# A change to a kernel

A Trainium2 kernel in raw Bass. Each change is traced through the code before it is run; then its result is given, and at the end why.

## The inputs

From the reference program:

~~~python
kernel_name = 'mk_gnn_resnorm_d1_gnn_r8_3df9fb'
_drawn_inputs = setup_inputs
def setup_inputs(seed: int=0):
    np.random.seed(seed)
    _w = jnp.asarray
    def _rec_inputs():
        import jax
        import jax.numpy as jnp
        _gk = jax.random.key(seed)
        x = -0.0006008 + 1.001 * jax.random.normal(jax.random.fold_in(_gk, 1), (6250, 128), jnp.float32)
        src = jax.random.randint(jax.random.fold_in(_gk, 2), (100000,), 0, 6250, jnp.int32)
        dst = jax.random.randint(jax.random.fold_in(_gk, 3), (100000,), 0, 6250, jnp.int32)
        _o = jnp.argsort(dst, stable=True)
        src = src[_o]
        dst = dst[_o]
        edge_attr_128 = 0.000167468 + 1.0002 * jax.random.normal(jax.random.fold_in(_gk, 11), (100000, 128), jnp.float32)
        return (x, src, dst, edge_attr_128)
    x, src, dst, edge_attr_128 = _rec_inputs()
    def _L0_gnn_setup():
        import jax, jax.numpy as jnp
        import numpy as np
        N_NODES = 2500
        N_EDGES = 40000
        D = 128
        LN_EPS = 1e-05
        key = jax.random.key(seed)
        k1, k2, k3, k4 = jax.random.split(key, 4)
        x = jax.random.normal(k1, (N_NODES, D), dtype=jnp.float32)
        edge_index = jax.random.randint(k2, (2, N_EDGES), 0, N_NODES, dtype=jnp.int64)
        edge_attr = jax.random.normal(k3, (N_EDGES, D), dtype=jnp.float32)
        W = jax.random.normal(k4, (3 * D, D), dtype=jnp.float32) / np.sqrt(3 * D)
        b = jnp.zeros((D,), dtype=jnp.float32)
        gamma = jnp.ones((D,), dtype=jnp.float32)
        beta = jnp.zeros((D,), dtype=jnp.float32)
        return {'x': x, 'edge_index': edge_index, 'edge_attr': edge_attr, 'W': W, 'b': b, 'gamma': gamma, 'beta': beta}
    _L0_gnn_all = _L0_gnn_setup()
    _L0_gnn_in = {k: v for k, v in _L0_gnn_all.items() if k in ('W', 'b', 'gamma', 'beta')}
    del _L0_gnn_all
    return {'x': x, 'src': src, 'dst': dst, 'edge_attr_128': edge_attr_128, 'L0_gnn_W': _L0_gnn_in['W'], 'L0_gnn_b': _L0_gnn_in['b'], 'L0_gnn_gamma': _L0_gnn_in['gamma'], 'L0_gnn_beta': _L0_gnn_in['beta']}
def setup_inputs(seed=0):
    import zlib
    import numpy as np
    out = dict(_drawn_inputs(seed))
    spreads = {'L0_gnn_b': (0.0, 0.1), 'L0_gnn_gamma': (1.0, 0.2), 'L0_gnn_beta': (0.0, 0.1)}
    factors = {}
    for name, (base, spread) in spreads.items():
        noise = np.random.default_rng([zlib.crc32(name.encode()), seed]).standard_normal(out[name].shape)
        drawn = base * np.exp(spread * noise) if base else spread * noise
        out[name] = jnp.asarray(drawn.astype(out[name].dtype))
    for name, factor in factors.items():
        out[name] = (out[name] * factor).astype(out[name].dtype)
    return out
~~~

## The kernel

This version passes the check below. Parts that the changes do not touch are left out, as marked.

~~~python
import concourse.bass as bass
from concourse import mybir
from contextlib import ExitStack
F32 = mybir.dt.float32
BF16 = mybir.dt.bfloat16
I32 = mybir.dt.int32
ALU = mybir.AluOpType
ACT = mybir.ActivationFunctionType
AX = mybir.AxisListType
P = 128
D = 128
LN_EPS = 1e-5
COLS = 8
# ... lines 14 to 16 left out
RING = 4
UNIT = 256
UJ = UNIT // P
SJ = 2 * UJ
AHEAD = 3
LEAD = 22
HS_RING = 8
FETCH = 4
# ... lines 25 to 31 left out
def bass_gnn_resnorm(nc, x, src, dst, edge, W, b, gamma, beta, out):
    N = x.shape[0]
    E = src.shape[0]
    NB = -(-N // P)
    N_LAST = N - (NB - 1) * P
    NG = -(-E // GE)
    OVER = NG * GE - E
    C = NG * COLS
    BK = NB + 1
    NR = NG + 1
    NQ = -(-NB // 4)
    FUSED = 2 * NG - LEAD
    NLIST = 512
    W_MAX = NB * P - WN
    LEAST = -(-(E - NB * (UNIT - 1)) // UNIT)
    FIRST_FULL = (LEAD - 8) // 2
    IDLE = -(4 * FIRST_FULL - 4 - NB * (UNIT - 1) // UNIT)
    SHIFT = UNIT // 2
# ... lines 50 to 52 left out
    STAGED = 2 * STEPS - FUSED - FETCH
    LOOPED = -(-(FUSED + max(FETCH, STAGED)) // PAIRS) * PAIRS
# ... lines 55 to 60 left out
    assert OVER % 4 == 0 and OVER <= HALF and NG == 98 and LEAD % 2 == 0
    assert (FUSED + FETCH) % 2 == 0 and STAGED >= 2 and FUSED + STAGED <= LOOPED and C % DC == 0 and DU * DV >= BK
    tabB = nc.dram_tensor("tabB", (NB * P, 3 * D), BF16)
    near = nc.dram_tensor("near", (NG, GE), BF16)
    rows = nc.dram_tensor("rows", (E + BK * UNIT + NB // 2 * SHIFT + 2 * GE, ROW), F32)
# ... lines 66 to 73 left out
    with ctx:
# ... lines 75 to 80 left out
        bank = [ctx.enter_context(nc.psum_tensor(f"bank{i}", [P, 512], F32)) for i in range(8)]
# ... lines 82 to 84 left out
        iota_blk = sb("iota_blk", [P, BK], BF16)
# ... lines 86 to 88 left out
        before = sb("before", [P, P], BF16)
# ... lines 90 to 119 left out
        cnt = sb("cnt", [NR, BK])
        cum = sb("cum", [NR, BK])
        room_of = sb("room_of", [P, BK])
        r_ent = sb("r_ent", [P, 4])
        end_at = sb("end_at", [P, BK])
        front = sb("front", [P, BK])
        base = sb("base", [P, BK])
        start = sb("start", [P, BK])
        pad_at = sb("pad_at", [P, BK])
        pad_i = sb("pad_i", [1, BK], I32)
        full_i = sb("full_i", [1, BK], I32)
# ... lines 131 to 134 left out
        blk_i, off_i = pair_i[:, :, 0:2], pair_i[:, :, 2:4]
# ... lines 136 to 140 left out
        SUMS, TABA, HS, PRE = NB * ROW, NB * 3 * D // 2, HS_RING // 2 * SJ * ROW, 2 * SJ * D
# ... lines 142 to 146 left out
        hs_low = [hs_room[:, k * SJ * ROW:(k + 1) * SJ * ROW].rearrange("p (j c) -> p j c", j=SJ) for k in range(HS_RING // 2)]
        pre_room = room[:, SUMS + TABA + HS:SUMS + TABA + HS + PRE]
        pre = [pre_room[:, k * SJ * D:(k + 1) * SJ * D].rearrange("p (j d) -> p j d", j=SJ) for k in range(2)]
        selT_room = room[:, SUMS + TABA + HS + PRE:SUMS + TABA + HS + PRE + 512].bitcast(BF16)
        selT = [selT_room[:, k * SJ * P:(k + 1) * SJ * P] for k in range(2)]
# ... lines 152 to 161 left out
        fl_i = small[0:NR, 2 * NB:2 * NB + 2 * BK].bitcast(I32).rearrange("p (v b) -> p v b", v=2)
        at0 = 2 * NB + 2 * BK
# ... lines 164 to 169 left out
        reached = small[:, at1:at1 + 4 * BK].rearrange("p (c b) -> p c b", c=4)
        at2 = at1 + 4 * BK
        only = small[:, at2:at2 + 4 * NB].rearrange("p (c b) -> p c b", c=4)
# ... lines 173 to 202 left out
        turn = sb("turn", [P, 2 * HALF + GE + RING * COLS * BK // 2])
        eT = [turn[:, h * HALF:(h + 1) * HALF] for h in range(2)]
        hot_dT = [turn[:, 2 * HALF + h * HALF:2 * HALF + (h + 1) * HALF].bitcast(BF16) for h in range(2)]
        hot_room = turn[:, 2 * HALF + GE:2 * HALF + GE + RING * COLS * BK // 2].bitcast(BF16)
        hot = [hot_room[:, k * COLS * BK:(k + 1) * COLS * BK].rearrange("p (j b) -> p j b", j=COLS) for k in range(RING)]
# ... lines 208 to 210 left out
        prod = sb("prod", [P, COLS, BK])
# ... lines 212 to 216 left out
        sel_more = sb("sel_more", [P, SJ * P])
        sel_flat = [late[:, k * SJ * P:(k + 1) * SJ * P] for k in range(RING)] + [sel_more[:]]
        sel = [r.rearrange("p (j n) -> p j n", j=SJ) for r in sel_flat]
        sel_top = [r.bitcast(BF16).rearrange("p (j n h) -> p j n h", j=SJ, h=2)[:, :, :, 1] for r in sel_flat]
        MSG = RING * SJ * P
        msg_room = late[:, MSG:MSG + 2 * SJ * ROW].rearrange("p (k j c) -> p k j c", k=2, j=SJ)
        JUNK = MSG + 2 * SJ * ROW
        junk_room = late[:, JUNK:JUNK + 2 * SJ * D]
        MORE_HS = JUNK + 2 * SJ * D
        hs_high = [late[:, MORE_HS + k * SJ * ROW:MORE_HS + (k + 1) * SJ * ROW].rearrange("p (j c) -> p j c", j=SJ) for k in range(HS_RING // 2)]
        hs = hs_low + hs_high
        assert MORE_HS + HS_RING // 2 * SJ * ROW <= NB * P
        junk = [junk_room[:, k * SJ * D:(k + 1) * SJ * D].rearrange("p (j d) -> p j d", j=SJ) for k in range(2)]
# ... lines 230 to 234 left out
        SCALES = MORE_HS + HS_RING // 2 * SJ * ROW
        ssq, std, rstd = [late[:, SCALES + 2 * SJ * k:SCALES + 2 * SJ * (k + 1)].rearrange("p (v j) -> p v j", v=2) for k in range(3)]
        assert SCALES + 6 * SJ <= NB * P
# ... lines 238 to 250 left out
        E_BANK, H_BANK, T_BANK, A_BANK, O_BANK = 1, 2, 4, 5, 7
        ranks_early = bank[0][:, 0:BK]
        ranks_ps = bank[T_BANK][:, 384:384 + BK]
        turned = bank[T_BANK][:].bitcast(BF16)[:, 0:SJ * P]
        iota_ps = bank[T_BANK][:, 256:256 + P]
# ... lines 256 to 330 left out
        h_done = sem("edges_multiplied")
        rank_mm = sem("ranks_summed")
# ... lines 333 to 336 left out
        st_ready = sem("rows_staged")
# ... lines 338 to 341 left out
        hs_ready = sems("hs_loaded", HS_RING)
        n_sel = sem("selectors_made")
        n_selT = sem("selectors_turned")
        n_selTc = sem("selT_copied")
# ... lines 346 to 369 left out
        assert 2 * RANKS_AT <= LEAD and A_AT + NQ <= LEAD - 2 and LIST_AT + 10 <= LEAD - FETCH and FOLD_AT < LIST_AT
        U0 = 5
        U1 = (NG - 1) // RING - 1
        def below(n, d, lim):
            return isinstance(n, int) and n + d < lim
        def group_trips(eng, step):
            for g in range(RING * U0):
                step(g, g % RING, g // RING)
            with eng.Fori(U0, U1) as u:
                for k in range(RING):
                    step(u * RING + k, k, u)
            for g in range(RING * U1, NG):
                step(g, g % RING, g // RING)
        def every_group(step):
            for g in range(NG):
                step(g, g % RING, g // RING)
# ... lines 386 to 391 stand in the diff
                step(s, s % HS_RING, s // HS_RING * 2, s // HS_RING, lambda lag, s=s: s + lag >= 0)
            with eng.Fori(1, whole) as i:
                for c in range(HS_RING):
                    step(i * HS_RING + c, c, i * 2, i, lambda lag: True)
            for s in range(whole * HS_RING, FUSED):
                step(s, s % HS_RING, s // HS_RING * 2, s // HS_RING, lambda lag: True)
        def drain_trips(eng, n_trips, step):
            first = LOOPED // PAIRS
            for s in range(FUSED, LOOPED):
                step(s, s % HS_RING, s // HS_RING * 2, None, lambda lag: True)
            with eng.Fori(first, n_trips + (first - 1)) as i:
# ... lines 403 to 406 left out
        HS_TURN = FUSED + FETCH
        hs_first = [next(m for m in range(HS_TURN, HS_TURN + PAIRS) if m % PAIRS == k) for k in range(PAIRS)]
        hs_base = [len(range(k, HS_TURN, HS_RING)) - hs_first[k] // PAIRS for k in range(PAIRS)]
        def hs_at(s, c, q, r, lag):
            if isinstance(s, int):
                m = s + lag
                if m < HS_TURN:
                    return m % HS_RING, m // HS_RING + 1
# ... lines 415 to 418 left out
            return (c + lag) % HS_RING, r + ((c + lag) // HS_RING + 1)
        def hs_free(s, lag, drained):
            ring = PAIRS if drained else HS_RING
            return None if below(s, lag, ring) else s + (lag - ring + 1)
        def o_at(s, c, lag):
            return (s + lag) % 2 if isinstance(s, int) else (c + lag) % 2
        SEL_RING = RING + 1
        SEL_TURN = (FUSED - 2) // (RING * SEL_RING) * (RING * SEL_RING)
# ... lines 427 to 433 left out
        def groups_without_window(eng):
            wide = eng.alloc_register("wide_groups")
# ... lines 436 to 439 left out
        def entry(eng, regs, table, s, top):
            eng.load(regs, table[0:1, bass.ds(s, 1), :].rearrange("o s v -> o (s v)"))
            return [eng.snap(r, min_val=0, max_val=top) for r in regs]
        def slot(c, lag):
            return (c + lag) % RING
        block = ctx.enter_context(nc.Block())
        @block.sync
        def _(sp):
# ... lines 448 to 455 left out
            def load_edges(g, k):
                last = isinstance(g, int) and g == NG - 1
# ... lines 458 to 470 left out
            def fill_pad(bk):
                n = UNIT + SHIFT if bk % 2 == 0 and bk < NB - 1 else UNIT
                at = sp.value_load(pad_i[0:1, bk:bk + 1], min_val=0, max_val=E + NB * UNIT + NB // 2 * SHIFT)
                sp.dma_start(rows_ap[bass.ds(at, n), :].rearrange("(p j) c -> p j c", j=n // P),
# ... lines 475 to 477 left out
            regs = [sp.alloc_register(f"sp_off{v}") for v in range(2)]
            def landed(k, u):
                sp.wait_ge(st_free[k], (u + 1) * 16 * COLS)
            def load_pair(s, c, q, r, drained=False):
                kk, _ = hs_at(s, c, q, r, FETCH)
                at = entry(sp, regs, off_i, s + FETCH, E + NB * UNIT + NB // 2 * SHIFT)
# ... lines 484 to 486 left out
                for v in range(2):
                    sp.dma_start(hs[kk][:, v * UJ:(v + 1) * UJ, :],
                                 rows_ap[bass.ds(at[v], UNIT), :].rearrange("(p j) c -> p j c", j=UJ)).then_inc(hs_ready[kk], 16)
            with sp.If_eq(groups_without_window(sp), 0):
                def load_near(g, k):
                    sp.dma_start(near_bc[:, k, :], near.ap()[bass.ds(g, 1), :].rearrange("o e -> (o e)").partition_broadcast(P)).then_inc(n_ready[k], 16)
                def load_window(g, k):
                    for h in range(2):
                        at = sp.value_load(w_i[0:1, bass.ds(h * NG + g, 1)], min_val=0, max_val=3 * W_MAX)
                        sp.dma_start(win[0:WR, k, h, :], tabB_parts[bass.ds(at, WR), :]).then_inc(w_ready[k], 16)
# ... lines 497 to 503 left out
                def step(g, k, u):
                    if not (isinstance(g, int) and g + AHEAD >= NG):
                        kk = slot(k, AHEAD)
# ... lines 507 to 509 left out
                        if not below(g, 0, 1):
                            sp.wait_ge(hdt_made, g)
                            sp.wait_ge(h_done, 2 * g)
# ... lines 513 to 519 left out
                    for h in range(2):
# ... lines 521 to 529 left out
                        if s + FETCH == HS_RING // 2:
# ... lines 531 to 533 left out
                every_group(step)
            with sp.Else():
# ... lines 536 to 538 left out
                def step(g, k, u):
                    if not (isinstance(g, int) and g + AHEAD >= NG):
                        if not below(g, 0, 1):
                            sp.wait_ge(e_turned, 2 * g)
                        load_edges(g + AHEAD, slot(k, AHEAD))
# ... lines 544 to 553 left out
            def step(s, c, q, r, on):
                if isinstance(s, int) and FUSED <= s < FUSED + STAGED:
# ... lines 556 to 574 left out
        def _(pool):
# ... lines 576 to 581 left out
            nc.gpsimd.iota(iota_blk[:], [[1, BK]], base=0, channel_multiplier=0,
                           allow_small_or_imprecise_dtypes=True).then_inc(s_iota, 1)
            nc.gpsimd.iota(iota_list[:], [[1, NLIST]], base=0, channel_multiplier=0,
                           allow_small_or_imprecise_dtypes=True).then_inc(s_iota, 1)
            nc.gpsimd.memset(eps128[:], D * LN_EPS).then_inc(s_iota, 1)
            nc.gpsimd.memset(eps[:], LN_EPS).then_inc(s_iota, 1)
            nc.gpsimd.memset(fill[:], 0.0).then_inc(s_zero, 1)
            nc.gpsimd.memset(more[:], 1.0).then_inc(s_zero, 1)
            nc.gpsimd.memset(front[:, 0:BK:2], 0.0).then_inc(s_iota, 1)
            nc.gpsimd.memset(front[:, 1:BK:2], float(SHIFT)).then_inc(s_iota, 1)
            pool.wait_ge(s_zero, 3)
            nc.gpsimd.memset(from_u[:, :, 0, :], 1.0).then_inc(s_iota, 1)
            nc.gpsimd.memset(fill[:, :, D:ROW], -1.0).then_inc(s_iota, 1)
# ... lines 595 to 614 stand in the diff
                pool.wait_ge(s_alo, NQ)
                def gather_b(g, k):
                    pool.wait_ge(dsti_ready, g + 1)
                    if not below(g, 0, RING):
                        pool.wait_ge(st_ready, 2 * (g - RING) + 2)
                    settle()
                    for j in range(COLS):
                        nc.gpsimd.indirect_dma_start(b_rows[:, k, j, :], None, tabB.ap(),
                                                     bass.IndirectOffsetOnAxis(dst_idx[:, k, j:j + 1], 0)).then_inc(b_ready[k], 16)
                def step(g, k, u):
                    if not (isinstance(g, int) and g + 2 >= NG):
                        gather_b(g + 2, (k + 2) % RING)
                    scatter(g, k)
# ... lines 628 to 635 left out
        def _(pe):
# ... lines 637 to 701 left out
            def sum_counts():
                pe.wait_ge(s_cnt_r, 1)
                pe.matmul(bank[T_BANK][0:NR, 0:BK], upto[0:NR, 0:NR], cnt[:], start=True, stop=True).then_inc(s_cum, 1)
# ... lines 705 to 731 left out
            def ranks(g, k):
                pe.wait_ge(hot_made, g + 1)
                if not below(g, 0, 1):
                    pe.wait_ge(rank_read, g)
                    for j in range(COLS):
                        pe.matmul(ranks_early, not_before[:], hot[slot(k, -1)][:, j, :], start=False, stop=False, skip_group_check=True)
# ... lines 738 to 740 left out
            def ranks_from_base(g, k):
                pe.wait_ge(hot_made, g + 1)
                pe.wait_ge(rank_read, g)
                if g == RANKS_AT:
                    pe.wait_ge(s_rbase, 1)
                    pe.wait_ge(s_iota_ps, 1)
                pe.matmul(ranks_ps, ident[0:NG, g:g + 1].to_broadcast([NG, P]), cum[0:NG, :], start=True, stop=False, skip_group_check=True)
                for j in range(COLS):
                    mm = pe.matmul(ranks_ps, before[:], hot[k][:, j, :], start=False, stop=(j == COLS - 1), skip_group_check=True)
                mm.then_inc(rank_mm, 1)
            def turn_edges(g, k, u, h):
                if h == 0:
                    pe.wait_ge(e_ready[k], u * 16 + 16)
                if not below(2 * g + h, 0, 1):
                    pe.wait_ge(eT_ready, 2 * g + h)
                for t in range(4):
                    j = 4 * h + t
                    mm = pe.transpose(bank[E_BANK][:, t * P:(t + 1) * P], e_sb[:, k, j * D:(j + 1) * D], ident[:])
                mm.then_inc(e_turned, 1)
# ... lines 760 to 801 left out
            regs = [pe.alloc_register(f"pe_blk{v}") for v in range(2)]
            def sum_tile(s, c, jj, fused=False):
                kk, o = sel_at(s, c, -2, fused), o_ps[o_at(s, c, -2)]
                if jj == 0:
                    pe.wait_ge(n_msg, s - 1)
                    if not below(s, -3, 1):
                        pe.wait_ge(n_run, 2 * (s - 3))
                mm = pe.matmul(o[:, jj // UJ, :], sel[kk][:, jj, :], msg_room[:, o_at(s, c, -2), jj, :],
                               start=(jj % UJ == 0), stop=(jj % UJ == UJ - 1))
                if jj == SJ - 1:
                    mm.then_inc(n_o, 1)
            def sum_pair(s, c):
                for jj in range(SJ):
                    sum_tile(s, c, jj)
            def turn_selectors(s, c, fused=False):
                pe.wait_ge(n_sel, s + 2)
                if not below(s, 1, 1):
                    pe.wait_ge(n_selTc, s + 1)
                for j in range(SJ):
                    mm = pe.transpose(turned[:, j * P:(j + 1) * P], sel_top[sel_at(s, c, 1, fused)][:, j, :], ident_bf[:])
                mm.then_inc(n_selT, 1)
            def select_tile(s, c, at, jj):
                b2 = (c + 1) % 2
                if jj == 0:
                    pe.wait_ge(n_selTc, s + 2)
                    if not below(s, 1, 2):
                        pe.wait_ge(n_pre, s)
                for part in range(3):
                    mm = pe.matmul(bank[A_BANK + b2][:, jj * D:(jj + 1) * D], selT[b2][:, jj * P:(jj + 1) * P],
                                   tabA[:, bass.ds(at[jj // UJ], 1), part, :], start=(part == 0), stop=(part == 2))
                if jj == SJ - 1:
                    mm.then_inc(n_a, 1)
            def select_a(s, c, at):
                for jj in range(SJ):
                    select_tile(s, c, at, jj)
            with pe.If_eq(groups_without_window(pe), 0):
                def first_edges(h):
                    turn_edges(0, 0, 0, h)
# ... lines 840 to 843 left out
                def edges_times_w(g, k, h):
                    if not below(g, 0, 1):
                        pe.wait_ge(eT_ready, 2 * g + h + 1)
                        pe.wait_ge(st_ready, 2 * g + h - 1)
                        for t in range(4):
                            pe.matmul(bank[H_BANK + h][:, t * D:(t + 1) * D], eT[h][:, t * P:(t + 1) * P], wc[:, 2, :], start=(t == 0), stop=False,
                                      skip_group_check=True)
                    if h == 0:
                        pe.wait_ge(hdt_made, g + 1)
                        pe.wait_ge(w_ready[k], g // RING * 32 + 32)
                    for t in range(4):
                        pick_t = hot_dT[k % 2][0:WR, (4 * h + t) * P:(4 * h + t + 1) * P]
                        mm = pe.matmul(bank[H_BANK + h][:, t * D:(t + 1) * D], pick_t, win[0:WR, k, h, :], start=False, stop=(t == 3),
# ... lines 857 to 863 stand in the diff
                            if below(s, 0, 0):
                                pe.wait_ge(s_list, 1)
                                pe.wait_ge(s_alo, NQ)
                            at = entry(pe, regs, blk_i, s + 1, NB - 1)
                        summing, selecting = not below(s, -2, 0), not below(s, 1, 0)
                        if g > 0:
                            turn_edges(g, k, u, h)
                        elif h == 0:
                            first_edges(0)
                            first_edges(1)
                        t = 2 * g + h
                        if A_AT < t <= A_AT + NQ:
                            a_minus_high(t - A_AT - 1)
                        if summing:
                            for jj in range(SJ):
                                sum_tile(s, c, jj, True)
                        if selecting:
                            pe.wait_ge(n_sel, s + 2)
                        if h == 0 and g + 1 < RANKS_AT:
                            ranks(g + 1, slot(k, 1))
                        elif h == 0 and g + 1 < NG:
                            ranks_from_base(g + 1, slot(k, 1))
                        if selecting:
                            turn_selectors(s, c, True)
                        edges_times_w(g, k, h)
                        if selecting:
                            select_a(s, c, at)
# ... lines 891 to 910 left out
                every_group(step)
            with pe.Else():
# ... lines 913 to 929 left out
                def step(g, k, u):
                    for h in range(2):
                        turn_edges(g, k, u, h)
                        if h == 0 and not (isinstance(g, int) and g == NG - 1):
                            ranks(g + 1, slot(k, 1))
# ... lines 935 to 937 left out
                        else:
                            pe.wait_ge(st_ready, 2 * g + h - 1)
# ... lines 940 to 942 left out
                        mm.then_inc(h_done, 1)
                group_trips(pe, step)
                def step(s, c, q, r, on):
                    if on(1):
                        at = entry(pe, regs, blk_i, s + 1, NB - 1)
                    if on(-2):
                        sum_pair(s, c)
                    if on(1):
                        turn_selectors(s, c)
                        select_a(s, c, at)
                pe.wait_ge(s_list, 1)
                pair_trips(pe, step)
            pe.wait_ge(st_ready, 2 * NG)
            def step(s, c, q, r, on):
                if on(1):
                    at = entry(pe, regs, blk_i, s + 1, NB - 1)
                    turn_selectors(s, c)
                if on(-2):
                    sum_pair(s, c)
                if on(1):
                    select_a(s, c, at)
# ... lines 964 to 975 left out
        def _(act):
# ... lines 977 to 1006 left out
            def number_rows(g, k, u):
                if not below(g, 0, RING):
                    act.wait_ge(st_free[k], u * 16 * COLS)
                nc.scalar.copy(stage[:, k, :, D], lo_f[:, bass.ds(g * COLS, COLS)]).then_inc(lo_ready, 1)
            def copy_edges(g, h):
                act.wait_ge(e_turned, 2 * g + h + 1)
                if not below(g, 0, 1):
                    act.wait_ge(h_done, 2 * g + h - 1)
                nc.scalar.copy(eT[h], bank[E_BANK][:]).then_inc(eT_ready, 1)
            def stage_rows(g, k, h):
                act.wait_ge(h_done, 2 * g + h + 1)
                nc.scalar.copy(stage[:, k, 4 * h:4 * h + 4, 0:D],
                               bank[H_BANK + h][:].rearrange("p (t d) -> p t d", t=4)).then_inc(st_ready, 1)
# ... lines 1020 to 1034 left out
            def copy_selT(s, c):
                b2 = (c + 1) % 2
                act.wait_ge(n_selT, s + 2)
                if not below(s, 1, 2):
                    act.wait_ge(n_a, s)
                nc.scalar.copy(selT[b2], turned).then_inc(n_selTc, 1)
            def squares(s, c):
                b2 = c % 2
                act.wait_ge(n_pre, s + 1)
                if not below(s, 0, 2):
                    act.wait_ge(n_rs, s - 1)
                for j in range(SJ):
                    a = nc.scalar.activation(junk[b2][:, j, :], pre[b2][:, j, :], ACT.Square, accum_out=ssq[:, b2, j:j + 1])
                a.then_inc(n_ssq, 1)
            def roots(s, c):
                b2 = c % 2
                act.wait_ge(n_ssq, s + 1)
# ... lines 1052 to 1058 stand in the diff
                        t = 2 * g + h
                        if A_AT < t <= A_AT + NQ:
                            a_mid(t - A_AT - 1)
                        if h == 1:
                            number_rows(g, k, u)
                        if not below(s, 1, 0):
                            copy_selT(s, c)
                        if not below(s, 0, 0):
                            squares(s, c)
                        if h == 0 and not below(g, 0, 1):
                            stage_rows(g - 1, slot(k, -1), 1)
                        if h == 1:
                            stage_rows(g, k, 0)
                        if not below(s, 0, 0):
                            roots(s, c)
                        if A_AT < t <= A_AT + NQ:
                            a_low(t - A_AT - 1)
# ... lines 1076 to 1082 stand in the diff
                    a_mid(q)
                    a_low(q)
                def step(g, k, u):
                    for h in range(2):
                        copy_edges(g, h)
                    number_rows(g, k, u)
                group_trips(act, step)
                def step(s, c, q, r, on):
                    if on(1):
                        copy_selT(s, c)
                    if on(0):
                        squares(s, c)
                        roots(s, c)
                pair_trips(act, step)
            def step(s, c, q, r, on):
                if on(1):
                    copy_selT(s, c)
                if on(0):
                    squares(s, c)
                    roots(s, c)
# ... lines 1103 to 1121 left out
        def _(dve):
# ... lines 1123 to 1205 left out
            halves = idx_f[:, 1, :].rearrange("g (h e) -> g h e", h=2)
            nc.vector.tensor_reduce(w_high[:], halves, AX.X, ALU.max)
            link(nc.vector.tensor_reduce(w_low[:], halves, AX.X, ALU.min))
# ... lines 1209 to 1232 left out
            link(nc.vector.scalar_tensor_tensor(room_of[:], bank[3][:, 0:BK], float(UNIT), front[:], ALU.add, ALU.add))
# ... lines 1234 to 1240 left out
            def block_onehot(g, k, numbers):
                if not below(g, 0, RING):
                    dve.wait_ge(rank_mm, g - 2)
                nc.vector.tensor_tensor(hot[k], numbers.unsqueeze(1).to_broadcast([P, COLS, BK]),
                                        hi_bf[:, bass.ds(g * COLS, COLS)].unsqueeze(2).to_broadcast([P, COLS, BK]),
                                        ALU.is_equal).then_inc(hot_made, 1)
            block_onehot(0, 0, iota_blk[:])
            block_onehot(1, 1, iota_blk[:])
# ... lines 1249 to 1271 left out
            def read_counts():
                link(nc.vector.memset(cnt[:], 0.0))
                dve.wait_ge(s_cnt, 1)
                nc.vector.tensor_copy(cnt[0:NG, :], bank[T_BANK][0:NG, 0:BK]).then_inc(s_cnt_r, 1)
# ... lines 1276 to 1291 left out
            def list_rows():
                dve.wait_ge(s_cum, 1)
                link(nc.vector.tensor_copy(cum[:], bank[T_BANK][0:NR, 0:BK]))
# ... lines 1295 to 1334 left out
            def list_entries():
                nc.vector.tensor_scalar(pad_at[:], end_at[:], float(-UNIT), None, ALU.add)
                nc.vector.memset(reached[:, :, NB:BK], 0.0)
# ... lines 1338 to 1342 left out
                link(nc.vector.tensor_tensor(only, reached[:, :, 0:NB], reached[:, :, 1:BK], ALU.subtract))
# ... lines 1344 to 1347 left out
            def list_tables():
                dve.wait_ge(s_l4, 1)
                nc.vector.tensor_copy(blk_i, bank[T_BANK][0:1, :].rearrange("o (s v) -> o s v", v=2))
# ... lines 1351 to 1357 left out
            def rank_products(g, k, counted):
                dve.wait_ge(rank_mm, g + 1)
                if not below(g, 0, 1):
                    dve.wait_ge(rank_sum, g)
                nc.vector.tensor_tensor(prod[:], hot[k], counted.unsqueeze(1).to_broadcast([P, COLS, BK]), ALU.mult).then_inc(rank_read, 1)
            def rank_sums(g):
                dve.wait_ge(rank_read, g + 1)
                if not below(g, 0, 1):
                    dve.wait_ge(pos_ready, g)
                nc.vector.tensor_reduce(rank_f[:], prod[:], AX.X, ALU.add).then_inc(rank_sum, 1)
            def positions(g, k, u):
                dve.wait_ge(rank_sum, g + 1)
                if not below(g, 0, RING):
                    dve.wait_ge(st_free[k], u * 16 * COLS)
                nc.vector.tensor_tensor(pos_idx[:, k, :], rank_f[:], dup[:, bass.ds(g * COLS, COLS)], ALU.add).then_inc(pos_ready, 1)
            regs = [dve.alloc_register(f"dve_blk{v}") for v in range(2)]
            def add_run(s, c, at, v):
                if v == 0:
                    dve.wait_ge(n_o, s - 2)
                if not (v == 0 and below(s, -3, 1)):
                    dve.wait_ge(n_run, 2 * (s - 3) + v)
                yb = sums[:, bass.ds(at[v], 1), :].squeeze(1)
                nc.vector.tensor_tensor(yb, yb, o_ps[o_at(s, c, -3)][:, v, :], ALU.add).then_inc(n_run, 1)
            def add_pair(s, c, q, r):
                b2, kk = c % 2, hs_at(s, c, q, r, 0)[0]
                dve.wait_ge(n_a, s + 1)
                if not below(s, 0, 2):
                    dve.wait_ge(n_ssq, s - 1)
                    dve.wait_ge(n_msg, s - 1)
                nc.vector.tensor_tensor(pre[b2], bank[A_BANK + b2][:].rearrange("p (j d) -> p j d", j=SJ),
                                        hs[kk][:, :, 0:D], ALU.add).then_inc(n_pre, 1)
            def root_inverse(s, c):
                b2 = (c - 1) % 2
                dve.wait_ge(n_std, s)
                if not below(s, -1, 2):
                    dve.wait_ge(n_msg, s - 2)
                nc.vector.reciprocal(rstd[:, b2, :], std[:, b2, :]).then_inc(n_rs, 1)
            def messages(s, c):
                b2 = (c - 1) % 2
                dve.wait_ge(n_rs, s)
                if not below(s, -1, 2):
                    dve.wait_ge(n_o, s - 2)
                for j in range(SJ):
                    a = nc.vector.scalar_tensor_tensor(msg_room[:, b2, j, 0:D], pre[b2][:, j, :], rstd[:, b2, j:j + 1],
                                                       floor[:], ALU.mult, ALU.max)
                a.then_inc(n_msg, 1)
            def selectors(s, c, q, r, numbers, fused=False):
                kk, hk, free = sel_at(s, c, 2, fused), hs_at(s, c, q, r, 2), sel_free(s, 2, fused)
                dve.wait_ge(hs_ready[hk[0]], hk[1] * 32)
                if free is not None:
                    dve.wait_ge(n_o, free)
                nc.vector.tensor_tensor(sel[kk], numbers.unsqueeze(1).to_broadcast([P, SJ, P]),
                                        hs[hk[0]][:, :, D].unsqueeze(2).to_broadcast([P, SJ, P]), ALU.is_equal).then_inc(n_sel, 1)
            after_setup = chain[0]
            dve.wait_ge(s_wi, 1)
            with dve.If_eq(groups_without_window(dve), 0):
                def dst_selectors(g, k, u):
                    dve.wait_ge(n_ready[k], u * 16 + 16)
                    if not below(g, 0, 2):
                        dve.wait_ge(h_done, 2 * g - 2)
                    nc.vector.tensor_scalar(hot_dT[k % 2], near_bc[:, k, :], third[:], None, ALU.is_equal).then_inc(hdt_made, 1)
                rank_products(0, 0, ranks_early)
# ... lines 1420 to 1426 stand in the diff
                        s, c, q, r = pair_of(g, h)
                        if not below(s, -3, 0):
                            at = entry(dve, regs, blk_i, s - 3, NB - 1)
                            add_run(s, c, at, 0)
                        if not below(s, -1, 0):
                            root_inverse(s, c)
                        if not below(s, -3, 0):
                            add_run(s, c, at, 1)
                        if not below(s, -1, 0):
                            messages(s, c)
                        if not below(s, 0, 0):
                            add_pair(s, c, q, r)
                        if h == 0:
                            if not last:
                                dst_selectors(g + 1, k1, u1)
                        elif not last:
                            rank_sums(g + 1)
                        if not below(s, 1, 0):
                            dve.wait_ge(n_selTc, s + 2)
                        if h == 0 and not last:
                            rank_products(g + 1, k1, ranks_early if g + 1 < RANKS_AT else ranks_ps)
                        if h == 0 and g + 2 < NG:
                            block_onehot(g + 2, slot(k, 2), iota_ps[:, 0:BK] if 2 * g > LIST_AT + 8 else iota_blk[:])
                        if s + 2 == 0:
                            dve.wait_ge(s_am, NQ)
                        if not below(s, 2, 0):
                            selectors(s, c, q, r, iota_ps, True)
                        if h == 1 and not last:
                            positions(g + 1, k1, u1)
# ... lines 1456 to 1473 left out
                    if 2 * g == LIST_AT:
                        list_rows()
                    if 2 * g == LIST_AT + 2:
                        list_places()
                    if 2 * g == LIST_AT + 4:
                        list_groups()
                    if 2 * g == LIST_AT + 6:
                        list_entries()
                    if 2 * g == LIST_AT + 8:
                        list_tables()
                        dve.wait_ge(s_list, 1)
# ... lines 1485 to 1490 stand in the diff
                for q in range(4):
                    dve.wait_ge(s_tab[q], 16 * (NQ // 4 + (q < NQ % 4)))
                for h in range(2):
                    o = dst_i.rearrange("p (g j) -> p j g", j=COLS)[:, 4 * h:4 * h + 4, :]
                    a = nc.vector.tensor_copy(o, bank[2 + h][:, 0:4 * NG].rearrange("p (j g) -> p j g", j=4))
                a.then_inc(s_col, 1)
                dve.wait_ge(s_col, 2)
                def dst_numbers(g, k):
                    nc.vector.tensor_copy(dst_idx[:, k, :], dst_i[:, bass.ds(g * COLS, COLS)]).then_inc(dsti_ready, 1)
                dst_numbers(0, 0)
                dst_numbers(1, 1)
# ... lines 1502 to 1518 left out
                rank_products(0, 0, ranks_early)
                rank_sums(0)
                positions(0, 0, 0)
                def step(g, k, u):
                    last = isinstance(g, int) and g == NG - 1
                    k1, u1 = slot(k, 1), u + (k + 1) // RING
                    if not (isinstance(g, int) and g + 2 >= NG):
                        block_onehot(g + 2, slot(k, 2), iota_blk[:])
                    if not last:
                        rank_products(g + 1, k1, ranks_early)
                        rank_sums(g + 1)
                        positions(g + 1, k1, u1)
                    if not (isinstance(g, int) and g + 2 >= NG):
# ... lines 1532 to 1536 left out
                    for h in range(2):
                        dve.wait_ge(h_done, 2 * g + h + 1)
                        parts = b_part[:, k, 4 * h:4 * h + 4, :, :]
                        if not (h == 0 and below(g, 0, 1)):
                            dve.wait_ge(st_ready, 2 * g + h)
# ... lines 1542 to 1545 left out
                        nc.vector.tensor_tensor(stage[:, k, 4 * h:4 * h + 4, 0:D],
                                                bank[H_BANK + h][:].rearrange("p (t d) -> p t d", t=4),
                                                b_whole, ALU.add).then_inc(st_ready, 1)
# ... lines 1549 to 1553 left out
                def step(s, c, q, r, on):
                    if on(-3):
                        at = entry(dve, regs, blk_i, s - 3, NB - 1)
                        add_run(s, c, at, 0)
                    if on(-1):
                        root_inverse(s, c)
                    if on(-3):
                        add_run(s, c, at, 1)
                    if on(-1):
                        messages(s, c)
                    if on(0):
                        add_pair(s, c, q, r)
                    if on(2):
                        selectors(s, c, q, r, iota_row[:])
                pair_trips(dve, step)
            def step(s, c, q, r, on):
                if on(-3):
                    at = entry(dve, regs, blk_i, s - 3, NB - 1)
                if on(0):
                    add_pair(s, c, q, r)
                if on(-3):
                    add_run(s, c, at, 0)
                if on(-1):
                    root_inverse(s, c)
                if on(-3):
                    add_run(s, c, at, 1)
                if on(-1):
                    messages(s, c)
                if on(2):
                    selectors(s, c, q, r, iota_row[:])
# ... lines 1584 to 1631 left out
~~~

## The check

Each version is built for the chip and then run in the instruction-level simulator with its race detector on. The run must end, and the outputs must be finite and agree with the reference within bounds. A version can fail by a data race, a semaphore race, a deadlock, NaN or inf, wrong values, a read of memory that it has not written, or a refusal by the build. The simulator fills memory that was never written with NaN and refuses most reads of bytes that still belong to an earlier tile.

## Change 1, to the kernel above

~~~diff
--- before.py
+++ after.py
@@ -386,6 +386,9 @@
         def pair_of(g, h):
             s = 2 * g + h - LEAD
             return s, s % HS_RING, s // HS_RING * 2, s // HS_RING
+        def pair_at(s):
+            return s, s % HS_RING, s // HS_RING * 2, s // HS_RING
+        BY_GROUP = LEAD // 2
         def pair_trips(eng, step):
             whole = FUSED // HS_RING
             for s in range(-4, HS_RING):
@@ -595,20 +598,22 @@
             nc.gpsimd.memset(more[:, NB - 1:NB], float(FAR)).then_inc(s_iota, 1)
             def settle():
                 pool.sem_inc(s_turn, 1)
-            def scatter(g, k):
+            def scatter(g, k, halves=False):
                 pool.wait_ge(pos_ready, g + 1)
                 pool.wait_ge(lo_ready, g + 1)
-                early = isinstance(g, int) and g == 0
-                pool.wait_ge(st_ready, 2 * g + (1 if early else 2))
+                if halves and g > 0:
+                    pool.wait_ge(h_done, 2 * g + 2)
+                pool.wait_ge(st_ready, 2 * g + (1 if halves else 2))
                 settle()
                 for j in range(COLS):
-                    if early and j == COLS // 2:
-                        pool.wait_ge(st_ready, 2)
+                    if halves and j == COLS // 2:
+                        pool.wait_ge(st_ready, 2 * g + 2)
+                        settle()
                     nc.gpsimd.indirect_dma_start(rows_ap, bass.IndirectOffsetOnAxis(pos_idx[:, k, j:j + 1], 0),
                                                  stage[:, k, j, :], None).then_inc(st_free[k], 16)
             pool.wait_ge(s_wi, 1)
             with pool.If_eq(groups_without_window(pool), 0):
-                every_group(lambda g, k, u: scatter(g, k))
+                every_group(lambda g, k, u: scatter(g, k, g == 0 or g >= BY_GROUP))
             with pool.Else():
                 for k in range(4):
                     pool.wait_ge(s_tab[k], 16 * (NQ // 4 + (k < NQ % 4)))
@@ -857,7 +862,32 @@
                                        skip_group_check=True)
                     mm.then_inc(h_done, 1)
                 ranks(0, 0)
+                regs_b = [pe.alloc_register(f"pe_blk_b{v}") for v in range(2)]
+                def pairs_step(g, k, u):
+                    s = 2 * g - LEAD
+                    if g == BY_GROUP:
+                        turn_edges(g, k, u, 0)
+                    pe.wait_ge(n_sel, s + 3)
+                    turn_selectors(s, s % HS_RING, True)
+                    if g + 1 < NG:
+                        ranks_from_base(g + 1, slot(k, 1))
+                    turn_edges(g, k, u, 1)
+                    turn_selectors(s + 1, (s + 1) % HS_RING, True)
+                    edges_times_w(g, k, 0)
+                    edges_times_w(g, k, 1)
+                    at_a = entry(pe, regs, blk_i, s + 1, NB - 1)
+                    at_b = entry(pe, regs_b, blk_i, s + 2, NB - 1)
+                    if g + 1 < NG:
+                        turn_edges(g + 1, slot(k, 1), u + (k + 1) // RING, 0)
+                    select_a(s, s % HS_RING, at_a)
+                    select_a(s + 1, (s + 1) % HS_RING, at_b)
+                    for i in range(1 if g == BY_GROUP else 0, 1 if g == NG - 1 else 2):
+                        for jj in range(SJ):
+                            sum_tile(s + 1 + i, (s + 1 + i) % HS_RING, jj, True)
                 def step(g, k, u):
+                    if g >= BY_GROUP:
+                        pairs_step(g, k, u)
+                        return
                     for h in range(2):
                         s, c, q, r = pair_of(g, h)
                         if not below(s, 1, 0):
@@ -1052,7 +1082,23 @@
                 nc.scalar.activation(std[:, b2, :], ssq[:, b2, :], ACT.Sqrt, bias=eps128[:]).then_inc(n_std, 1)
             act.wait_ge(s_wi, 1)
             with act.If_eq(groups_without_window(act), 0):
+                def pairs_step(g, k, u):
+                    s = 2 * g - LEAD
+                    if g > BY_GROUP:
+                        stage_rows(g - 1, slot(k, -1), 0)
+                    copy_edges(g, 0)
+                    copy_selT(s, s % HS_RING)
+                    copy_edges(g, 1)
+                    copy_selT(s + 1, (s + 1) % HS_RING)
+                    stage_rows(g - 1, slot(k, -1), 1)
+                    for i in range(1 if g == BY_GROUP else 0, 2):
+                        squares(s - 1 + i, (s - 1 + i) % HS_RING)
+                        roots(s - 1 + i, (s - 1 + i) % HS_RING)
+                    number_rows(g, k, u)
                 def step(g, k, u):
+                    if g >= BY_GROUP:
+                        pairs_step(g, k, u)
+                        return
                     for h in range(2):
                         s, c, q, r = pair_of(g, h)
                         copy_edges(g, h)
@@ -1076,7 +1122,10 @@
                         if A_AT <= t < A_AT + NQ:
                             a_high(t - A_AT)
                 every_group(step)
+                stage_rows(NG - 1, (NG - 1) % RING, 0)
                 stage_rows(NG - 1, (NG - 1) % RING, 1)
+                squares(FUSED - 1, (FUSED - 1) % HS_RING)
+                roots(FUSED - 1, (FUSED - 1) % HS_RING)
             with act.Else():
                 for q in range(NQ):
                     a_high(q)
@@ -1420,7 +1469,35 @@
                 rank_sums(0)
                 positions(0, 0, 0)
                 dst_selectors(0, 0, 0)
+                def pairs_step(g, k, u):
+                    s = 2 * g - LEAD
+                    k1, u1 = slot(k, 1), u + (k + 1) // RING
+                    selectors(*pair_at(s), iota_ps, True)
+                    for i in range(1 if g == BY_GROUP else 0, 2):
+                        add_pair(*pair_at(s - 1 + i))
+                    for i in range(2):
+                        if s + i >= 3:
+                            at = entry(dve, regs, blk_i, s + i - 3, NB - 1)
+                            add_run(s + i, (s + i) % HS_RING, at, 0)
+                            add_run(s + i, (s + i) % HS_RING, at, 1)
+                    if g + 1 < NG:
+                        dst_selectors(g + 1, k1, u1)
+                    for i in range(1 if g == BY_GROUP else 0, 2):
+                        root_inverse(s + i, (s + i) % HS_RING)
+                        messages(s + i, (s + i) % HS_RING)
+                    dve.wait_ge(n_selTc, s + 3)
+                    if g + 1 < NG:
+                        rank_products(g + 1, k1, ranks_ps)
+                    if g + 2 < NG:
+                        block_onehot(g + 2, slot(k, 2), iota_ps[:, 0:BK])
+                    selectors(*pair_at(s + 1), iota_ps, True)
+                    if g + 1 < NG:
+                        rank_sums(g + 1)
+                        positions(g + 1, k1, u1)
                 def step(g, k, u):
+                    if g >= BY_GROUP:
+                        pairs_step(g, k, u)
+                        return
                     last = isinstance(g, int) and g == NG - 1
                     k1, u1 = slot(k, 1), u + (k + 1) // RING
                     for h in range(2):
@@ -1485,6 +1562,7 @@
                         nc.vector.tensor_copy(iota_ps, iota_row[:]).then_inc(s_iota_ps, 1)
                         dve.wait_ge(s_iota_ps, 1)
                 every_group(step)
+                add_pair(*pair_at(FUSED - 1))
             with dve.Else():
                 chain_fused, chain[0] = chain[0], after_setup
                 dve.wait_ge(dst_t, 1)
~~~

### Trace

1. Diff in order.
- `pair_at`, `BY_GROUP = 11`: indices only.
- Pool `scatter(g, k, halves)`: new wait on `h_done`, `st_ready` split, second `settle()`, for g = 0 and g >= 11.
- PE `pairs_step`: `regs_b`; reorders work on E_BANK 1, H_BANK 2/3, T_BANK 4, A_BANK 5/6 and `o_ps`; semaphores `n_sel`, `n_selT`, `n_a`, `n_o`, `rank_mm`, `h_done`.
- ACT `pairs_step`: moves staging, `copy_selT`, squares and roots. The tail gains stage half 0 of group 97 and pair 173.
- DVE `pairs_step`: reorders selectors, `add_pair`, runs, messages, rank work. The tail gains `add_pair(173)`.

2. Entry at g = 11, s = 0. The old step at g = 10 ended with selectors 0 and 1 made (`n_sel` = 2), selector 0 turned and copied, and `n_a` = 1. DVE makes selector 2 (`n_sel` = 3), then `add_pair(0)` waits `n_a` >= 1. PE waits `n_sel` >= 3, turns selectors 1 and 2; `select_a(0)` and `select_a(1)` serve pairs 1 and 2. ACT does `squares(0)`, `roots(0)`; DVE `root_inverse(1)` waits `n_std` >= 1. Counts meet. PE then sums i = 1 only: `sum_tile(2)` waits `n_msg` >= 1, given by `messages(1)`.

3. Does a middle trip, g = 20, s = 18, deadlock? At entry `n_sel` = 20, `n_a` = 19, `n_pre` = 18, `n_msg` = 17, `n_o` = 17. DVE makes selector 20 (`n_sel` = 21), `add_pair(17)` and `add_pair(18)` need `n_a` 18 and 19, and `n_msg` 16 and 17: met. `add_run(19)` needs `n_o` >= 17: met. PE turns 19 and 20; the second needs `n_selTc` >= 20, from ACT `copy_selT(18)`, which needs `n_selT` >= 20 and `n_a` >= 18. `edges_times_w(20, 0)` needs `st_ready` >= 39, given by `stage_rows(19, ., 0)` at the head of ACT's step; half 1 needs 40, given after `copy_selT(19)`, whose transpose PE has already issued. `select_a(19)` needs `n_pre` >= 19, given. The sums need `n_msg` 18 and 19, and `n_run` >= 34, which `add_run(19)` reaches (pairs 0 to 16). No cycle shows.

4. Staging: PE needs `st_ready` 2g-1 before writing H_BANK half 0, and pool needs `st_ready` 2g+1 before the first four indirect DMAs. In the `If_eq` branch that the change touches, `st_ready` is incremented only by ACT in half order. Slot reuse: `number_rows(g)` waits `st_free[k]` on ACT before `stage_rows(g, ...)`, one step later. The staging slot is safe, and the second half waits 2g+2.

5. End: g = 97, s = 172. PE sums pair 171; the drain at s = 174 sums 172. DVE tail `add_pair(173)` needs `n_a` >= 174, which `select_a(173 - 1 + 1)`, that is `select_a(173)`, exceeds (pair 174 gives 175). ACT's tail squares and roots cover 173. The drain's `root_inverse(174)` needs `n_std` >= 174: met. `add_run` stopped at pair 170, and the drain resumes at 171.

6. T_BANK 4 is shared: `turned` occupies fp32 columns 0 to 255, `iota_ps` 256 to 383, `ranks_ps` from 384. All have 128 partitions. The Trainium skill's PSUM page says two engines touching one bank and quadrant at once is a collision even at disjoint columns, so the bank must be ordered as a whole.

7. DVE against PE there: `selectors(s)` reads `iota_ps` before `n_sel` reaches s+3, and PE waits for exactly that before its first transpose. `rank_products`, `block_onehot` and `selectors(s+1)` follow `dve.wait_ge(n_selTc, s + 3)`; that count implies both turns, and the rank matmuls lying between them, are done. The next PE write waits `n_sel` s+5, after these reads. Ordered.

8. DVE against ACT: DVE's reads after the s+3 wait come after both copies. The next step's `selectors` precedes the next turn, which precedes the next copy. Ordered.

9. PE against ACT: is any PE write to bank 4 free to meet `copy_selT`? PE order is `turn_selectors(s, ...)`, then `ranks_from_base(g + 1, slot(k, 1))`, then `turn_edges`, then `turn_selectors(s + 1, ...)`. The first turn raises `n_selT` to s+2. ACT's `copy_selT(s)` waits `n_selT` >= s+2 and then reads `turned` in bank 4. For g = 11 that is `n_selT` = 2.

10. `ranks_from_base(12)` waits `hot_made` >= 13 and `rank_read` >= 12. Both were reached by DVE in step 10 (`block_onehot(12)`, `rank_products(11)`). `s_rbase` and `s_iota_ps` matter only at g == RANKS_AT, and `s_iota_ps` is a setup event. None of these follows `copy_selT(0)`. The only wait on `n_selTc` >= 2 is in `turn_selectors(1)`, after the rank matmuls. So nine matmuls write bank 4, columns from 384, while ACT may read columns 0 to 255 of all partitions.

11. Could the other direction order them, with the copy after the ranks? ACT waits only on `n_selT`, whose increment sits on the last transpose before the ranks. `copy_edges(g, 0)` precedes the copy, but for g > 11 its transposes were done in the previous PE step, so nothing ties it to the ranks. In the old step the ranks came before `turn_selectors`, so `n_selT` covered them through the in-order PE completion, and the following bank write waited `n_sel`, itself behind `n_selTc`. The swap removed that cover.

12. Remaining banks: E_BANK turns wait `eT_ready`; A_BANK writes wait `n_pre`; the `o_ps` layout is left out, so its bank separation cannot be settled. The sync load waits are also left out.

13. Weighing: waits balance and no value fault appears. The fault is an unordered PE write and ACT read in bank 4, repeated at g = 11 to 96, with PE going straight from turn to ranks. A bank conflict report is expected first, provided the detector judges by bank; the bytes themselves do not overlap.

Verdict before the run: it fails with a data race (chance of passing: 24 in 100).

### Result

The version failed with a data race.

~~~text
PsumBankConflict: PSUM bank conflict (core 0): Activation READ(bank4) and the earlier PE WRITE(bank4) both use PSUM bank 4, partitions 0-31, and nothing orders them: the earlier instruction is PE instruction #831 and engine Activation is only synchronized with PE instructions through #822.
Prior Instruction I-14488 :  PE Matmult out=[dt.float32@bank4_set+384:[[512, 128], [1, 50]]] in=[dt.bfloat16@turn_set+4446:[[5696, 128], [1, 50]], dt.bfloat16@before_set:[[128, 128], [1, 128]]] start_tensor_calc=False stop_tensor_calc=True tile_size=(128, 128) tile_position=(0, 0)  update:S[ranks_summed]++1
Current Instruction I-35347 : ACT TensorCopy wait:S[selectors_turned]>=2 out=[dt.bfloat16@room_set+38146:[[38900, 128], [1, 512]]] in=[dt.bfloat16@bank4_set:[[1024, 128], [1, 512]]]  update:S[selT_copied]++1
~~~

## Trying a fix

Steps 9 to 11 found this fault. The prior line's PE matmul #831, at `bank4_set+384` with `ranks_summed`, belongs to `ranks_from_base(12)`; the current line is `copy_selT(0)` waiting `selectors_turned` >= 2, which covers PE only through #822. The matmuls must precede that turn.

~~~diff
--- before.py
+++ after.py
@@ -869,7 +869,7 @@
                         turn_edges(g, k, u, 0)
                     pe.wait_ge(n_sel, s + 3)
-                    turn_selectors(s, s % HS_RING, True)
                     if g + 1 < NG:
                         ranks_from_base(g + 1, slot(k, 1))
+                    turn_selectors(s, s % HS_RING, True)
                     turn_edges(g, k, u, 1)
                     turn_selectors(s + 1, (s + 1) % HS_RING, True)
~~~

`n_selT` >= s + 2 then covers the rank matmuls. Before them, `n_sel` >= s + 3 follows DVE's earlier bank 4 reads and its wait for `n_selTc` >= s + 1, so the previous copy is finished too. Their `hot_made` and `rank_read` counts come from the preceding DVE step, so no new cycle appears. The left-out `o_ps` banks and sync loads could still hide a second fault, but the printed counts meet. Chance of passing: 79 in 100.

The patched version passed the check.

The run confirms that the swapped calls close the race; it was made in the simulator, not on a chip. The patch cures the fault: the rank matmuls now precede the increment that releases the copy. It takes away only the overlap of those matmuls with `copy_selT(s)`, which was the fault, and leaves the rest of the change as it was. A wait for `n_selTc` >= s + 2 before `ranks_from_base` in the failing order would likely do as well.

## Why change 1 failed

The PSUM page of the Trainium skill has engines kept apart by bank and quadrant, so disjoint columns do not help. The old step issued the ranks before the turn, so the `n_selT` increment came after them in PE order, and the next write to the bank waited behind `n_selTc`.

A chip could be harmed too (not run): by the PSUM page an overlapping ACT read and PE write raises `PSUM_COLLISION` (status 1004) and the read mostly returns wrong data.

The trace in hindsight. The verdict before the run was right, and by the real cause. Steps 9 to 11 decided it.

Step 1 is false for g = 0 in its list for the pool: the `h_done` wait stands under `if halves and g > 0`, and the `st_ready` split was already there for g = 0. Only the second `settle()` is new at g = 0.

Step 3 is false in "`n_pre` = 18": the previous step ran `add_pair(15)` and `add_pair(16)`, so `n_pre` is 17. Its later counts hold, since `add_pair(17)` and `add_pair(18)` give 19.

Step 10 is false in "The only wait on `n_selTc` >= 2 is in `turn_selectors(1)`": `select_tile` at s = 0 also waits `s + 2` = 2. It too comes after the ranks. Step 10 is also false in calling `s_iota_ps` a setup event: DVE raises it inside its `step`, at `2 * g == LIST_AT + 8`. The assert `LIST_AT + 10 <= LEAD - FETCH` puts that at group 8 or earlier, so it gives no order at g = 11 and later.

Step 11 is false in "ACT waits only on `n_selT`" for g > 11: `copy_selT(s)` then also waits `n_a` >= s. That count is reached by `select_a(s - 2)` in the previous PE step, before the ranks, so it orders nothing here.

The result settles step 13's doubt whether the detector judges by bank. The patched version's pass closes step 12's doubts about `o_ps` and the left-out load waits for the simulator.

To carry over. When work on PE is reordered, check every PSUM bank shared by disjoint columns: a write moved behind the increment that releases another engine's read of the same bank and quadrant loses the order that the increment gave. Something else must then order the two, such as a wait for that read before the write.
